# A change to a kernel

A Trainium2 kernel in raw Bass. Each change is traced through the code before it is run; then its result is given, and at the end why.

## The kernel

This version passes the check below. Parts that the changes do not touch are left out, as marked.

~~~python
from contextlib import ExitStack
import numpy as np
import concourse.bass as bass
from concourse import mybir
STAGES = 6
F32 = mybir.dt.float32
U32 = mybir.dt.uint32
BF16 = mybir.dt.bfloat16
F32R = mybir.dt.float32r
ALU = mybir.AluOpType
ACT = mybir.ActivationFunctionType
AX = mybir.AxisListType.X
B, T, D = 4, 512, 256
N = B * T
NT = N // 128
S = 1601
ST = 13
NH = 16
E = 8
HID = 1024
CAP = 512
TRASH = E * CAP
NTILE = (2 * N + E * 255) // 256
MW = 4 * HID + 8
class Flow:
    def __init__(self, sem):
        self.names = ("pe", "act", "dve", "pool", "sp")
        self.q = {e: [] for e in self.names}
        self.new_sem = sem
        self.sem = {e: sem("s_" + e) for e in self.names}
        self.count = {}
        self.waited = {e: {} for e in self.names}
    def wait(self, eng, toks):
        for t in toks:
            if t is None:
                continue
            if isinstance(t, list):
                self.wait(eng, t)
                continue
            key, val = t
            if self.waited[eng].get(key, 0) < val:
                self.waited[eng][key] = val
                self.q[eng].append((None, self.sem[key], val))
    def put(self, eng, fn, toks, inc=True):
        self.wait(eng, toks)
        if not inc:
            self.q[eng].append((fn, None, 0))
            return None
        self.count[eng] = self.count.get(eng, 0) + 1
        self.q[eng].append((fn, self.sem[eng], 1))
        return (eng, self.count[eng])
    def dma(self, eng, key, fn, toks):
        if key not in self.sem:
            self.sem[key] = self.new_sem(key)
        self.wait(eng, toks)
        self.count[key] = self.count.get(key, 0) + 16
        self.q[eng].append((fn, self.sem[key], 16))
        return (key, self.count[key])
    def last(self, *engs):
        return [(e, self.count[e]) for e in engs if self.count.get(e)]
    def fence(self):
        now = self.last(*self.sem)
        for e in self.names:
            self.wait(e, [t for t in now if t[0] != e])
    def play(self, name, eng):
        for fn, sem, val in self.q[name]:
            if fn is None:
                eng.wait_ge(sem, val)
            elif sem is None:
                fn(eng)
            else:
                fn(eng).then_inc(sem, val)
class Ring:
    def __init__(self, aps):
        self.aps = list(aps)
        self.free = [[] for _ in self.aps]
        self.n = 0
    def take(self):
        i = self.n % len(self.aps)
        self.n += 1
        return i, self.aps[i], self.free[i]
    def done(self, i, *toks):
        self.free[i] = list(toks)
def build(nc, d, out):
    with ExitStack() as ctx:
        def sem(name):
            return ctx.enter_context(nc.semaphore(name))
        fl = Flow(sem)
        psum = ctx.enter_context(nc.psum_tensor("psum", [128, 8, 512], F32))
        uid = [0]
        def alloc(c, shape, dt=F32, name="t"):
            uid[0] += 1
            return c.enter_context(nc.sbuf_tensor(f"{name}{uid[0]}", shape, dt))
        def mm(o, lhsT, rhs, start, stop, *w, inc=False):
            return fl.put("pe", lambda e: e.matmul(o, lhsT, rhs, start=start, stop=stop), w, inc)
        def tr(o, i, *w, inc=False):
            n = i.shape[0]
            return fl.put("pe", lambda e: e.transpose(o, i, ident[0:n, 0:n]), w, inc)
        def act(o, i, f, *w, bias=0.0, scale=1.0, accum=None):
            return fl.put("act", lambda e: e.activation(o, i, f, bias=bias, scale=scale, accum_out=accum), w)
        def tt(eng, o, a, b, op, *w):
            return fl.put(eng, lambda e: e.tensor_tensor(o, a, b, op), w)
        def ts(eng, o, a, s1, s2, op0, op1, *w):
            if op1 is None:
                return fl.put(eng, lambda e: e.tensor_scalar(o, a, s1, None, op0), w)
            return fl.put(eng, lambda e: e.tensor_scalar(o, a, s1, s2, op0, op1), w)
        def stt(o, a, s, b, op0, op1, *w):
            return fl.put("dve", lambda e: e.scalar_tensor_tensor(out=o, in0=a, scalar=s, in1=b, op0=op0, op1=op1), w)
        def copy(eng, o, i, *w):
            if eng == "act":
                return fl.put(eng, lambda e: e.copy(o, i), w)
            return fl.put(eng, lambda e: e.tensor_copy(o, i), w)
        def red(o, i, op, *w, negate=False):
            return fl.put("dve", lambda e: e.tensor_reduce(o, i, AX, op, negate=negate), w)
        def rcp(o, i, *w):
            return fl.put("dve", lambda e: e.reciprocal(o, i), w)
        def fill(eng, o, v, *w):
            return fl.put(eng, lambda e: e.memset(o, v), w)
        def load(key, o, i, *w, eng="sp"):
            return fl.dma(eng, key, lambda e: e.dma_start(o, i), w)
        ident = alloc(ctx, [128, 128])[:, :]
        eps = alloc(ctx, [128, 1])[:, :]
        one = alloc(ctx, [128, 1])[:, :]
        c0 = fill("pool", ident, 0.0)
        c1 = fill("pool", eps, 1e-5)
        c1 = fill("pool", one, 1.0)
        c2 = fl.put("pool", lambda e: e.affine_select(out=ident, in_=ident, compare_op=ALU.not_equal, fill=1.0,
                                                      base=0, pattern=[[-1, 128]], channel_multiplier=1), [c0])
        for e in ("pe", "act", "dve"):
            fl.wait(e, [c2, c1])
        X = alloc(ctx, [128, NT, D])
# ... lines 132 to 134 left out
        PVW = d["pv"].shape[1]
        PV = alloc(ctx, [128, PVW])
        pv_in = load("dpv", PV[:, :], d["pv"])
        for e in ("act", "dve", "pool"):
            fl.wait(e, [pv_in])
        def pv(name, n):
            o = d["pv_at"][name]
            return PV[:, o:o + n]
        def bc_load(c, name, n, key):
            o = d["bc_at"][name]
            t = alloc(c, [128, n], name="bc")
            tok = load(key, t[:, :], d["bc"][:, o:o + n].rearrange("a n -> (a n)").partition_broadcast(128))
            return t, tok
        x_ready = [[t] for t in x_in]
        def ln_stats(c, src, n, waits, wide=1, rows=None, name="st"):
            st = alloc(c, [128, n, 6 * wide], name=name)
            mv = alloc(c, [128, n, 2], name=name)
            sd = alloc(c, [128, n], name=name)
            rs = alloc(c, [128, n], name=name)
            return ln_stats_in(st, mv, sd, rs, src, n, waits, wide, rows)
        def ln_stats_in(st, mv, sd, rs, src, n, waits, wide=1, rows=None):
            toks = []
            pre = []
            if rows and min(rows) < 128:
                pre = [fill("dve", mv[:, :, :], 1.0, *waits)]
            for t in range(n):
                r = rows[t] if rows else 128
                a = src(t)
                w = a.shape[-1] // wide
                for k in range(wide):
                    s = fl.put("dve", lambda e, o=st[0:r, t, 6 * k:6 * k + 6], i=a[:, w * k:w * k + w]:
                               e.bn_stats(o, i), list(waits))
                toks.append((r, s))
            for t in range(n):
                r, s = toks[t]
                m = fl.put("dve", lambda e, o=mv[0:r, t, :], i=st[0:r, t, :]: e.bn_aggr(o, i), [s] + pre)
            q = act(sd[:, :], mv[:, :, 1], ACT.Sqrt, m, bias=eps)
            r = rcp(rs[:, :], sd[:, :], q)
            return mv, sd, rs, r
        def ln_apply(eng, o, i, mv, rs, t, *w, rows=128):
            return ts(eng, o, i, mv[0:rows, t, 0:1], rs[0:rows, t:t + 1], ALU.subtract, ALU.mult, *w)
        def ln_affine(o, i, mv, rs, t, g, b, *w, rows=128):
            v = stt(o, i, mv[0:rows, t, 0:1], g[0:rows, :], ALU.subtract, ALU.mult, *w)
            return stt(o, o, rs[0:rows, t:t + 1], b[0:rows, :], ALU.mult, ALU.add, v)
        DR = {}
        z_fill = {}
        zt = alloc(ctx, [128, 2, D], name="zt")
        def dram(name, shape):
            DR[name] = nc.dram_tensor(name, shape, F32, kind="Internal").ap()
            return DR[name]
        xst = [alloc(ctx, [128, 4, 6], name="xst"), alloc(ctx, [128, NT, 2], name="xmv"),
               alloc(ctx, [128, NT], name="xsd"), alloc(ctx, [128, NT], name="xrs")]
        xmv, xrs = xst[1], xst[3]
        def x_stats(b):
            g = slice(4 * b, 4 * b + 4)
            _, _, _, x_stat[b] = ln_stats_in(xst[0], xmv[:, g, :], xst[2][:, g], xrs[:, g],
                                             lambda t: X[:, 4 * b + t, :], 4, x_ready[b])
        x_stat = [None] * B
        for b in range(B):
            x_stats(b)
        def mamba(L, R, rms):
            with ExitStack() as c:
                inw = alloc(c, [128, 2, 1024], name="inw")
                xpw = alloc(c, [128, 4, R + 32], name="xpw")
                dtw = alloc(c, [R, 512], name="dtw")
                outw = alloc(c, [128, 4, D], name="outw")
                w_in = load(L + "w", inw[:, :, :], d[L + "inw"])
                w_in = load(L + "w", xpw[:, :, :], d[L + "xpw"])
                w_in = load(L + "w", dtw[:, :], d[L + "dtw"])
                w_in = load(L + "w", outw[:, :, :], d[L + "outw"])
                scr = dram(L + "scr", [B, 32, T])
                xn_r = Ring([alloc(c, [128, D], name="xn")[:, :] for _ in range(2)])
                hT_r = Ring([alloc(c, [128, 2, T], name="hT")])
                xs_r = Ring([alloc(c, [128, 4, T + 3], name="xs")])
                sz_r = Ring([alloc(c, [128, 4, T], name="sz") for _ in range(2)])
                xc_r = Ring([alloc(c, [128, 4, T], name="xc") for _ in range(2)])
                dt_r = Ring([alloc(c, [128, 4, T], name="dt") for _ in range(2)])
                u_r = Ring([alloc(c, [128, 4, T], name="u") for _ in range(2)])
                tmp_r = Ring([alloc(c, [128, 4, T], name="tmp")])
                xd_r = Ring([alloc(c, [R + 32, T], name="xd")])
                bc_r = Ring([alloc(c, [128, 2, 2, T], name="bcr") for _ in range(3)])
                a_r = Ring([alloc(c, [128, 4, T], name="a") for _ in range(2)])
                bu_r = Ring([alloc(c, [128, 4, T], name="bu") for _ in range(3)])
                A = alloc(c, [128, 64], name="A")
                banks = Ring([psum[:, 4 + i, :] for i in range(4)])
                y_free = [[] for _ in range(4)]
                for x in a_r.aps:
                    za = fill("pool", x[:, :, 0:1], 0.0)
                for x in xs_r.aps:
                    zp = fill("pool", x[:, :, 0:3], 0.0)
                a0 = act(A[:, :], pv(L + "A_log", 64), ACT.Exp)
                a1 = ts("dve", A[:, :], A[:, :], -1.0, None, ALU.mult, None, a0)
                mv, rs, r = xmv, xrs, list(x_stat)
                if rms:
                    t0 = alloc(c, [128, NT], name="rms")
                    rs = alloc(c, [128, NT], name="rms")
                    s0 = act(t0[:, :], mv[:, :, 1], ACT.Sqrt, r)
                    s1 = tt("dve", t0[:, :], t0[:, :], xrs[:, :], ALU.mult, s0)
                    s2 = ts("dve", t0[:, :], t0[:, :], 1e-5, None, ALU.add, None, s1)
                    s3 = rcp(t0[:, :], t0[:, :], s2)
                    r = tt("dve", rs[:, :], xrs[:, :], t0[:, :], ALU.mult, s3)
                def phase_a(b, st):
                    ih, hT, hfree = hT_r.take()
                    bk = [banks.take() for _ in range(2)]
                    rd = []
                    for t in range(4):
                        i, xn, fr = xn_r.take()
                        n0 = ln_apply("dve", xn, X[:, 4 * b + t, :], mv, rs, 4 * b + t, r, fr)
                        for k in range(2):
                            p = tr(bk[k][1][:, 128 * t:128 * t + 128], xn[:, 128 * k:128 * k + 128],
                                   n0, bk[k][2], inc=True)
                        xn_r.done(i, p)
                    yield
                    hr = []
                    for k in range(2):
                        if rms:
                            e0 = act(hT[:, k, :], bk[k][1], ACT.Identity, p, hfree, scale=pv(L + "nw", 2)[:, k:k + 1])
                        else:
                            e0 = act(hT[:, k, :], bk[k][1], ACT.Identity, p, hfree)
                        banks.done(bk[k][0], e0)
                        hr.append(e0)
                    yield
                    ix, xs, xfree = xs_r.take()
                    iz, sz, zfree = sz_r.take()
                    xr = []
                    for ob in range(8):
                        i, bank, fr = banks.take()
                        for k in range(2):
                            p = mm(bank, inw[:, k, 128 * ob:128 * ob + 128], hT[:, k, :], k == 0, k == 1,
                                   w_in, hr, fr, inc=(k == 1))
                        yield
                        if ob < 4:
                            e0 = copy("act", xs[:, ob, 3:T + 3], bank, p, xfree, zp)
                            xr.append(e0)
                        else:
                            e0 = act(sz[:, ob - 4, :], bank, ACT.Silu, p, zfree)
                        banks.done(i, e0)
                    hT_r.done(ih, p)
                    st["sz"] = (iz, sz, e0)
                    ic, xc, cfree = xc_r.take()
                    itm, tmp, tfree = tmp_r.take()
                    cw = pv(L + "cw", 16)
                    cb = pv(L + "cb", 4)
                    for ob in range(4):
                        v = ts("dve", tmp[:, ob, :], xs[:, ob, 0:T], cw[:, 4 * ob:4 * ob + 1], cb[:, ob:ob + 1],
                               ALU.mult, ALU.add, xr[ob], tfree)
                        for k in range(1, 4):
                            v = stt(tmp[:, ob, :], xs[:, ob, k:k + T], cw[:, 4 * ob + k:4 * ob + k + 1],
                                    tmp[:, ob, :], ALU.mult, ALU.add, v)
                        yield
                    xs_r.done(ix, v)
                    xca = act(xc[:, :, :], tmp[:, :, :], ACT.Silu, v, cfree)
                    st["xc"] = (ic, xc, xca)
                    yield
                    i, bank, fr = banks.take()
                    for k in range(4):
                        p = mm(bank[0:R + 32, :], xpw[:, k, :], xc[:, k, :], k == 0, k == 3, xca, fr, inc=(k == 3))
                    yield
                    ixd, xd, xdfree = xd_r.take()
                    e0 = copy("dve", xd[:, :], bank[0:R + 32, :], p, xdfree)
                    banks.done(i, e0)
                    st["bc"] = load(L + f"scr{b}", scr[b], xd[R:R + 32, :], e0)
                    yield
                    idt, dt, dfree = dt_r.take()
                    ms = []
                    for db in range(4):
                        i, bank, fr = banks.take()
                        p = mm(bank, dtw[:, 128 * db:128 * db + 128], xd[0:R, :], True, True, e0, fr, inc=True)
                        yield
                        bias = pv(L + "dtb", 4)[:, db:db + 1]
                        m0 = ts("dve", dt[:, db, :], bank, bias, 0.0, ALU.add, ALU.max, p, dfree)
                        ab = act(tmp[:, db, :], bank, ACT.Abs, p, xca, m0, bias=bias)
                        banks.done(i, m0, ab)
                        ms.append(m0)
                    xd_r.done(ixd, p, st["bc"])
                    e1 = act(tmp[:, :, :], tmp[:, :, :], ACT.Exp, ab, scale=-1.0)
                    e2 = act(tmp[:, :, :], tmp[:, :, :], ACT.Ln, e1, bias=one)
                    yield
                    dtk = tt("dve", dt[:, :, :], dt[:, :, :], tmp[:, :, :], ALU.add, e2, ms)
                    tmp_r.done(itm, dtk)
                    st["dt"] = (idt, dt, dtk)
                    iu, u, ufree = u_r.take()
                    ut = tt("dve", u[:, :, :], dt[:, :, :], xc[:, :, :], ALU.mult, dtk, xca, ufree)
                    st["u"] = (iu, u, ut)
                    yield
                def step(g):
                    return next(g, None)
                sts = [{} for _ in range(B)]
                for _ in phase_a(0, sts[0]):
                    pass
                def fetch(q):
                    b, g = q // 8, q % 8
                    i, bcs, fr = bc_r.take()
                    for j in range(2):
                        tk = load(L + f"bc{i}", bcs[:, j, :, :],
                                  scr[b, 16 * j + 2 * g:16 * j + 2 * g + 2, :].partition_broadcast(128),
                                  sts[b]["bc"], fr)
                    return i, bcs, tk
                fetched = {0: fetch(0), 1: fetch(1)}
                def row(q, j):
                    return fetched[q // 2][1][:, j, q % 2, :].unsqueeze(1).to_broadcast([128, 4, T])
                def decay_and_input(q):
                    b, n = q // 16, q % 16
                    idt, dt, dtt = sts[b]["dt"]
                    iu, u, ut = sts[b]["u"]
                    ia, a, fa = a_r.take()
                    for db in range(4):
                        ea = act(a[:, db, 1:T], dt[:, db, 1:T], ACT.Exp, dtt, a1, za, fa,
                                 scale=A[:, 16 * db + n:16 * db + n + 1])
                    ib, bu, fb = bu_r.take()
                    eb = tt("dve", bu[:, :, :], u[:, :, :], row(q, 0), ALU.mult, ut, fetched[q // 2][2], fb)
                    return ia, a, ea, ib, bu, eb
                ready = decay_and_input(0)
                for b in range(B):
                    st = sts[b]
                    nxt = phase_a(b + 1, sts[b + 1]) if b + 1 < B else iter(())
                    iz, sz, szt = st["sz"]
                    ic, xc, xct = st["xc"]
                    idt, dt, dtt = st["dt"]
                    iu, u, ut = st["u"]
                    for n in range(16):
                        q = 16 * b + n
                        ia, a, ea, ib, bu, eb = ready
                        if q % 2 == 0 and q // 2 + 2 < 8 * B:
                            if n // 2 + 2 == 8:
                                for _ in nxt:
                                    pass
                            fetched[q // 2 + 2] = fetch(q // 2 + 2)
                        if n == 15:
                            for _ in nxt:
                                pass
                        if q + 1 < 16 * B:
                            ready = decay_and_input(q + 1)
                        for _ in range(3):
                            step(nxt)
                        flat = bu[:, :, :].rearrange("p a n -> p (a n)")
                        if n == 8 and b:
                            x_stats(b - 1)
                        eh = fl.put("dve", lambda e, a=a[:, :, :].rearrange("p a n -> p (a n)"), f=flat:
                                    e.tensor_tensor_scan(f, a, f, 0.0, ALU.mult, ALU.add), [ea, eb])
                        a_r.done(ia, eh)
                        ec = tt("dve", bu[:, :, :], bu[:, :, :], row(q, 1), ALU.mult, eh)
                        for db in range(4):
                            ey = mm(psum[:, db, :], ident, bu[:, db, :], n == 0, n == 15, ec,
                                    y_free[db] if n == 0 else None, inc=(db == 3))
                        bu_r.done(ib, ey)
                        if q % 2 == 1:
                            bc_r.done(fetched[q // 2][0], ec)
                    dt_r.done(idt, ea)
                    ys = []
                    for db in range(4):
                        v = stt(u[:, db, :], xc[:, db, :], pv(L + "D", 4)[:, db:db + 1], psum[:, db, :],
                                ALU.mult, ALU.add, ey, eb, xct)
                        y_free[db] = [v]
                        ys.append(tt("dve", u[:, db, :], u[:, db, :], sz[:, db, :], ALU.mult, v, szt))
                    xc_r.done(ic, v)
                    sz_r.done(iz, ys[-1])
                    for t in range(4):
                        i, bank, fr = banks.take()
                        for db in range(4):
                            p = mm(bank[:, 0:D], u[:, db, 128 * t:128 * t + 128], outw[:, db, :], db == 0, db == 3,
                                   ys, fr, inc=(db == 3))
                        xt = tt("dve", X[:, 4 * b + t, :], X[:, 4 * b + t, :], bank[:, 0:D], ALU.add, p)
                        banks.done(i, xt)
                    u_r.done(iu, p)
                    x_ready[b] = [xt]
                x_stats(B - 1)
            fl.fence()
        def to_features(src, o, banks, waits, ofree, pe_w=()):
            bk = [banks.take() for _ in range(2)]
            for t in range(4):
                for k in range(2):
                    p = tr(bk[k][1][:, 128 * t:128 * t + 128], src(t)[:, 128 * k:128 * k + 128],
                           waits(t), bk[k][2], inc=(t == 3 and k == 1))
            e0 = copy("act", o[:, 0, :], bk[0][1], p, ofree)
            banks.done(bk[0][0], e0)
            e1 = copy("dve", o[:, 1, :], bk[1][1], p, ofree)
            banks.done(bk[1][0], e1)
            return p, [e0, e1]
        def xattn0():
            with ExitStack() as c:
                z0 = fill("pool", zt[:, :, :], 0.0)
                bufs = (("m0", TRASH + N, TRASH, TRASH + 1), ("m1", 256 * NTILE, 256 * NTILE, 256 * NTILE))
                for n, rows_, held, got in bufs:
                    dram(n + "buf", [rows_, D])
                    dram(n + "res", [got, D])
                def clear():
                    for n, rows_, held, got in bufs:
                        for k in range(held // 256):
                            z_fill[n + "buf"] = load(n + "z", DR[n + "buf"][256 * k:256 * k + 256, :]
                                                     .rearrange("(t p) c -> p t c", p=128), zt[:, :, :], z0)
                    z_fill["m0buf"] = load("m0z", DR["m0res"][TRASH:TRASH + 1, :], zt[0:1, 0, :], z0)
# ... lines 427 to 436 left out
                P = [alloc(c, [128, 8, D], name="P") for _ in range(B)]
# ... lines 438 to 440 left out
                rn_r = Ring([alloc(c, [128, 16], name="rn")[:, :] for _ in range(2)])
                kv_r = Ring([psum[:, 0:2, :], psum[:, 2:4, :]])
                t_bank = Ring([psum[:, 4 + i, :] for i in range(4)])
                def head_norm(ps, r, p, rel):
                    i, sq, fs = sq_r.take()
                    j, rn, fr = rn_r.take()
                    k, kn, fk = kn_r.take()
                    s0 = act(sq[0:r, :].rearrange("p (a n) -> p a n", a=2), ps[0:r], ACT.Square, p, fs)
                    s1 = red(rn[0:r, :], sq[0:r, :].rearrange("p (h j) -> p h j", h=16), ALU.add, s0, fr)
                    sq_r.done(i, s1)
                    s2 = act(rn[0:r, :], rn[0:r, :], ACT.Sqrt, s1)
                    s3 = ts("dve", rn[0:r, :], rn[0:r, :], 1e-12, None, ALU.max, None, s2)
                    s4 = rcp(rn[0:r, :], rn[0:r, :], s3)
                    s5 = tt("dve", kn[0:r, :].rearrange("p (h j) -> p h j", h=16),
                            ps[0:r].rearrange("p a (h j) -> p (a h) j", h=8),
                            rn[0:r, :].unsqueeze(2).to_broadcast([r, 16, 64]), ALU.mult, s4, fk)
                    rn_r.done(j, s5)
                    rel(s0, s5)
                    return k, kn, s5
                Q = alloc(c, [128, NT, D], name="Q")
# ... lines 461 to 464 left out
                def q_normed():
                    for b in range(B):
                        w = [ln_apply("dve", Q[:, t, :], X[:, t, :], xmv, xrs, t, x_stat[b]) for t in range(4 * b, 4 * b + 4)]
                        yield
                        g = slice(4 * b, 4 * b + 4)
                        _, _, _, r1[b] = ln_stats_in(q_st[0], mv1[:, g, :], q_st[2][:, g], rs1[:, g],
                                                     lambda t: Q[:, 4 * b + t, :], 4, w)
                        yield
                with ExitStack() as cc:
                    wk = alloc(cc, [128, 2, 1024], name="wk")
# ... lines 475 to 487 left out
                    ctx_d = d["ctx"]
                    kvr = Ring([psum[:, 4:6, :]])
                    tb = Ring([psum[:, 6, :], psum[:, 7, :]])
                    st_free = []
                    def ctx_load(b):
                        ib, cx, fc = cx_r.take()
                        tk = load(f"cx{ib}", cx[:, 0:12, :], ctx_d[b, 0:1536, :].rearrange("(t p) c -> p t c", p=128), fc)
                        tk = load(f"cx{ib}", cx[0:rows[12], 12, :], ctx_d[b, 1536:S, :], fc)
                        return ib, cx, tk
                    def normed(b, o):
                        ib, cx, tk = loaded[b]
                        st, mv, sd, rs = stb
                        o["v"] = vt = []
                        m = [fill("dve", mv[:, :, :], 1.0, st_free)]
                        for t in range(ST):
                            q = rows[t]
                            s = fl.put("dve", lambda e, o=st[0:q, t, :], i=cx[0:q, t, :]: e.bn_stats(o, i), [tk])
                            m.append(fl.put("dve", lambda e, o=mv[0:q, t, :], i=st[0:q, t, :]: e.bn_aggr(o, i), [s, m[0]]))
                            if t % 3 == 2:
                                yield
                        r = act(sd[:, :], mv[:, :, 1], ACT.Sqrt, m, bias=eps)
                        yield
                        r = rcp(rs[:, :], sd[:, :], r)
                        for t in range(ST):
                            q = rows[t]
                            vt.append(ln_affine(cx[0:q, t, :], cx[0:q, t, :], mv, rs, t, g1, b1, r, rows=q))
                            if t % 2 == 1:
                                yield
                        st_free[:] = [vt[-1]]
                    def heads_out(b, e0, e1):
                        for hp in range(8):
# ... lines 519 to 522 left out
                            gT_free[:] = [p]
                            v0 = copy("dve", mT[0:64, hp, 0:64], bank[0:64, 0:64], p, mT_free[hp])
                            v1 = copy("dve", mT[64:128, hp, 64:128], bank[64:128, 64:128], p)
                            tb.done(i, v0, v1)
                            yield
                            i, bank, fr = tb.take()
                            p = mm(bank[:, 0:D], mT[:, hp, :], wo[:, hp, :], True, True, v0, v1, fr, inc=True)
                            mT_free[hp] = [p]
                            P_ready[b] = copy("act", P[b][:, hp, :], bank[:, 0:D], p)
                            tb.done(i, P_ready[b])
                            yield
                    def k_tile(t):
                        q = rows[t]
# ... lines 536 to 539 left out
                        j, vnT, fv = vnT_r.take()
                        e0 = copy("act", vnT[:, :, 0:q], bank[:, 0:256].rearrange("p (k n) -> p k n", k=2)[:, :, 0:q], p, fv)
                        tb.done(i, e0)
                        next(other, None)
                        ik, ps, fk = kvr.take()
                        for h in range(2):
                            for k in range(2):
                                p = mm(ps[0:q, h, :], vnT[:, k, 0:q], wk[:, k, 512 * h:512 * h + 512], k == 0, k == 1,
                                       e0, w_k, fk, inc=(h == 1 and k == 1))
                        vnT_r.done(j, p)
                        return head_norm(ps, q, p, lambda *x: kvr.done(ik, *x))
                    def g_tile(t, kk):
                        q = rows[t]
                        jk, kn, tkn = kk
                        for f in range(2):
                            for h in range(2):
                                p = mm(psum[:, 2 * f + h, :], cx[0:q, t, 128 * f:128 * f + 128],
                                       kn[0:q, 512 * h:512 * h + 512], t == 0, t == ST - 1, tkn,
                                       g_free if t == 0 else None, inc=(f == 1 and h == 1))
                        kn_r.done(jk, p)
                        return p
# ... lines 561 to 565 left out
                    for _ in normed(0, cur_n):
                        pass
                    other = iter(())
                    for b in range(B):
                        ib, cx, tk = loaded[b]
                        vt = cur_n["v"]
                        nxt_n = {}
                        ahead = normed(b + 1, nxt_n) if b + 1 < B else q_normed()
                        prev = k_tile(0)
                        for t in range(1, ST):
                            cur = k_tile(t)
                            next(ahead, None)
                            g_tile(t - 1, prev)
                            next(other, None)
                            prev = cur
                        p = g_tile(ST - 1, prev)
                        for g in (ahead, other):
                            for _ in g:
                                pass
                        cur_n = nxt_n
                        cx_r.done(ib, p)
# ... lines 587 to 600 left out
                def q_rows(b):
                    iq, qn, fq = qn_r.take()
                    w = []
                    for t in range(4):
                        w.append(ln_affine(qn[:, t, :], Q[:, 4 * b + t, :], mv1, rs1, 4 * b + t, g1, b1, r1[b], fq))
                    it, qT, ft = qT_r.take()
                    p, ev = to_features(lambda t: qn[:, t, :], qT, t_bank, lambda t: w[t], ft)
                    qn_r.done(iq, p)
                    return it, qT, ev
# ... lines 610 to 637 left out
                def q_out(tt_, got):
                    ih, qh, ee = got
                    b = tt_ // 4
                    i, bank, fr = t_bank.take()
                    for hp in range(8):
                        p3 = mm(bank[:, 0:D], qh[:, hp, :], P[b][:, hp, :], hp == 0, hp == 7, ee, P_ready[b], fr,
                                inc=(hp == 7))
                    qh_r.done(ih, p3)
                    v = tt("dve", Q[:, tt_, :], Q[:, tt_, :], bank[:, 0:D], ALU.add, p3)
                    t_bank.done(i, v)
                    x2t[tt_] = tt("dve", Q[:, tt_, :], Q[:, tt_, :], bo[:, :], ALU.add, v)
# ... lines 649 to 663 left out
                def rows2(b):
                    iq, qn, fq = qn_r.take()
                    w = []
                    for t in range(4):
                        w.append(ln_affine(qn[:, t, :], Q[:, 4 * b + t, :], mv2, rs2, 4 * b + t, g2, b2, r2, fq))
                    return iq, qn, w
                def turned(got):
                    iq, qn, w = got
                    it, qT, ft = qT_r.take()
                    p, ev = to_features(lambda t: qn[:, t, :], qT, t_bank, lambda t: w[t], ft)
                    qn_r.done(iq, p)
                    return it, qT, ev
# ... lines 676 to 746 left out
        def ffn0():
            with ExitStack() as c:
# ... lines 749 to 760 left out
                XF = alloc(c, [128, NT, D], name="XF")
# ... lines 762 to 842 left out
                def first_in(e):
                    i, W1, f1 = W1r.take()
                    k, b1, f3 = b1r.take()
                    j, xe, f = xe_r.take()
                    tk = load(f"m0e{i}", W1[:, :, :], d["m0W1"][e], f1)
                    o = d["bc_at"]["m0b1"] + HID * e
                    tk = load(f"m0e{i}", b1[:, :], d["bc"][:, o:o + HID].rearrange("a n -> (a n)").partition_broadcast(128), f3)
                    tx = load(f"m0x{j}", xe[:, :, :], buf[CAP * e:CAP * e + CAP, :].rearrange("(t p) c -> p t c", p=128), f, sc)
                    return i, W1, b1, tk, j, xe, tx
                def second_in(e):
                    j, W2, f2 = W2r.take()
                    l, b2, f4 = b2r.take()
                    tk = load(f"m0f{j}", W2[:, :, :], d["m0W2"][e], f2)
                    o = d["bc_at"]["m0b2"] + D * e
                    tk = load(f"m0f{j}", b2[:, :], d["bc"][:, o:o + D].rearrange("a n -> (a n)").partition_broadcast(128), f4)
                    return j, W2, b2, tk
# ... lines 859 to 884 left out
                def hidden_norm(e, got):
                    ihn, hN, m = got
                    st, mv, sd, rs = stb_r[e % 2]
                    for t in range(4):
                        a = fl.put("dve", lambda q, o=mv[:, t, :], i=st[:, t, :]: q.bn_aggr(o, i), [m])
                    r = act(sd[:, :], mv[:, :, 1], ACT.Sqrt, a, bias=eps)
                    r = rcp(rs[:, :], sd[:, :], r)
                    return ihn, hN, [ln_apply("dve", hN[:, t, :], hN[:, t, :], mv, rs, t, r) for t in range(4)]
# ... lines 893 to 933 left out
                R = alloc(c, [128, NT, D], name="R")
# ... lines 935 to 951 left out
        def xattn1():
            with ExitStack() as c:
# ... lines 954 to 998 left out
                def ctx_in(b):
                    ic, cT, fc = cT_r.take()
                    return ic, cT, load(f"x1c{ic}", cT[:, :, :], d["x1ctxT"][b], fc)
                ctxs = [ctx_in(0)]
                def pre(b, st):
# ... lines 1004 to 1046 left out
                    for qt in range(4):
                        W = 128 * (qt + 1)
# ... lines 1049 to 1075 left out
                for b in range(B):
# ... lines 1077 to 1079 left out
                    def scores(g, j, kt):
                        W = T - 128 * kt
# ... lines 1082 to 1092 left out
                    def divide(g, j, iob, obk, po):
                        for i in range(2):
                            lo, to = 64 * i, 32 * (2 * j + i)
                            ism, sm, fsm = sm_r.take()
                            rr = rcp(sm[to:to + 16, :], obk[lo + 32:lo + 48, :], po, fsm)
                            on = tt("dve", oT[to:to + 16, g, :], obk[lo:lo + 16, :], sm[to:to + 16, :], ALU.mult, rr, fo)
                            sm_r.done(ism, on)
                        obank.done(iob, on)
                        return on
# ... lines 1102 to 1106 left out
                    for n, (g, j, kt) in enumerate(todo):
                        ip, pT, ex = cur
                        W = T - 128 * kt
# ... lines 1110 to 1141 left out
        def ffn1():
            with ExitStack() as c:
# ... lines 1144 to 1150 left out
                WS = alloc(c, [128, MW], name="WS")
                w_s = load("m1s", WS[:, :], d["m1W"][E])
                def parts(W):
                    return (W[:, 0:2048].rearrange("p (k n) -> p k n", k=2),
                            W[:, 2048:4096].rearrange("p (o n) -> p o n", o=8), W[:, 4096:4104])
                banks = Ring([psum[:, i, :] for i in range(4)])
                fT = alloc(c, [128, 2, N], name="fT")
                FN = alloc(c, [128, NT, D], name="FN")
# ... lines 1159 to 1173 left out
                def wide(a):
                    return a.unsqueeze(2).to_broadcast([128, NT, E])
# ... lines 1176 to 1275 left out
                def fetch(t):
                    i, W, f = W_r.take()
                    tk = fl.dma("sp", f"m1w{i}", lambda e, t=t, W=W: e.dma_start(
                        W[:, :], d["m1W"][bass.ds(e.value_load(tei[0:1, t:t + 1], min_val=0, max_val=E - 1), 1), :, :]
                        .rearrange("a p n -> (a p) n")), [te_t, f])
                    return i, W, tk
                def fetch_rows(t):
                    j, xe, f = xe_r.take()
                    tx = load(f"m1x{j}", xe[:, :, :], buf[256 * t:256 * t + 256, :].rearrange("(a p) c -> p a c", p=128), f, sc)
                    return j, xe, tx
# ... lines 1286 to 1352 left out
        def _(eng):
            fl.play("sp", eng)
        @block.gpsimd
        def _(eng):
            fl.play("pool", eng)
        @block.scalar
        def _(eng):
            fl.play("act", eng)
        @block.vector
        def _(eng):
            fl.play("dve", eng)
        @block.tensor
        def _(eng):
            fl.play("pe", eng)
def _rows(w):
    k, f = w.shape
    return np.ascontiguousarray(w.reshape(k // 128, 128, f).transpose(1, 0, 2))
def _cols(v):
    return v.reshape(-1, 128).T
# ... lines 1372 to 1385 left out
    for L, s, conv, dtb in (("A", "L0_attn_", i["L0_attn_conv_w"], "dt_proj_b"),
                            ("B", "L1_attn_", i["L1_attn_conv_w"].reshape(512, 4), "dt_b")):
# ... lines 1388 to 1406 left out
    def slots(w):
        r = np.zeros((w.shape[0], 16, 32), w.dtype)
        r[:, :, 0:16] = w.reshape(w.shape[0], 16, 16)
        return r.reshape(w.shape[0], 512)
# ... lines 1411 to 1437 left out
def kernel(**inputs):
    import concourse.bacc as _bacc
    from concourse.bass_utils import run_bass_kernel_spmd as _run
    arrays, at, bat = layout({k: np.asarray(v) for k, v in inputs.items()})
    nc = _bacc.Bacc("TRN2", target_bir_lowering=False, num_devices=1)
    d = {k: nc.dram_tensor("in_" + k, v.shape, mybir.dt.from_np(v.dtype), kind="ExternalInput").ap()
         for k, v in arrays.items()}
    d["pv_at"], d["bc_at"] = at, bat
    out = nc.dram_tensor("out_0", (B, T, D), F32, kind="ExternalOutput").ap()
    build(nc, d, out)
    r = _run(nc, [{"in_" + k: v for k, v in arrays.items()}], core_ids=[0])
    return r.results[0]["out_0"]
~~~

## The check

Each version is built for the chip and then run in the instruction-level simulator with its race detector on. The run must end, and the outputs must be finite and agree with the reference within bounds. A version can fail by a data race, a semaphore race, a deadlock, NaN or inf, wrong values, a read of memory that it has not written, or a refusal by the build. The simulator fills memory that was never written with NaN and refuses most reads of bytes that still belong to an earlier tile.

## Change 1, to the kernel above

~~~diff
--- before.py
+++ after.py
@@ -190,8 +190,7 @@
             _, _, _, x_stat[b] = ln_stats_in(xst[0], xmv[:, g, :], xst[2][:, g], xrs[:, g],
                                              lambda t: X[:, 4 * b + t, :], 4, x_ready[b])
         x_stat = [None] * B
-        for b in range(B):
-            x_stats(b)
+        x_stats(0)
         def mamba(L, R, rms):
             with ExitStack() as c:
                 inw = alloc(c, [128, 2, 1024], name="inw")
@@ -216,30 +215,42 @@
                 a_r = Ring([alloc(c, [128, 4, T], name="a") for _ in range(2)])
                 bu_r = Ring([alloc(c, [128, 4, T], name="bu") for _ in range(3)])
                 A = alloc(c, [128, 64], name="A")
-                banks = Ring([psum[:, 4 + i, :] for i in range(4)])
+                banks = Ring([psum[:, 5 + i, :] for i in range(3)])
+                p_bank = Ring([psum[:, 4, :]])
                 y_free = [[] for _ in range(4)]
+                dg = alloc(c, [128, 20, 128], name="dg")
+                for k in range(16):
+                    dgt = act(dg[:, k, :], ident, ACT.Identity, scale=pv(L + "cw", 16)[:, k:k + 1])
+                for k in range(4):
+                    dgt = act(dg[:, 16 + k, :], ident, ACT.Identity, scale=pv(L + "D", 4)[:, k:k + 1])
                 for x in a_r.aps:
                     za = fill("pool", x[:, :, 0:1], 0.0)
                 for x in xs_r.aps:
                     zp = fill("pool", x[:, :, 0:3], 0.0)
                 a0 = act(A[:, :], pv(L + "A_log", 64), ACT.Exp)
                 a1 = ts("dve", A[:, :], A[:, :], -1.0, None, ALU.mult, None, a0)
-                mv, rs, r = xmv, xrs, list(x_stat)
                 if rms:
                     t0 = alloc(c, [128, NT], name="rms")
                     rs = alloc(c, [128, NT], name="rms")
-                    s0 = act(t0[:, :], mv[:, :, 1], ACT.Sqrt, r)
-                    s1 = tt("dve", t0[:, :], t0[:, :], xrs[:, :], ALU.mult, s0)
-                    s2 = ts("dve", t0[:, :], t0[:, :], 1e-5, None, ALU.add, None, s1)
-                    s3 = rcp(t0[:, :], t0[:, :], s2)
-                    r = tt("dve", rs[:, :], xrs[:, :], t0[:, :], ALU.mult, s3)
+                else:
+                    rs = xrs
                 def phase_a(b, st):
+                    if x_stat[b] is None:
+                        x_stats(b)
+                    r = x_stat[b]
+                    if rms:
+                        w = slice(4 * b, 4 * b + 4)
+                        s0 = act(t0[:, w], xmv[:, w, 1], ACT.Sqrt, r)
+                        s1 = tt("dve", t0[:, w], t0[:, w], xrs[:, w], ALU.mult, s0)
+                        s2 = ts("dve", t0[:, w], t0[:, w], 1e-5, None, ALU.add, None, s1)
+                        s3 = rcp(t0[:, w], t0[:, w], s2)
+                        r = tt("dve", rs[:, w], xrs[:, w], t0[:, w], ALU.mult, s3)
                     ih, hT, hfree = hT_r.take()
                     bk = [banks.take() for _ in range(2)]
                     rd = []
                     for t in range(4):
                         i, xn, fr = xn_r.take()
-                        n0 = ln_apply("dve", xn, X[:, 4 * b + t, :], mv, rs, 4 * b + t, r, fr)
+                        n0 = ln_apply("dve", xn, X[:, 4 * b + t, :], xmv, rs, 4 * b + t, r, fr)
                         for k in range(2):
                             p = tr(bk[k][1][:, 128 * t:128 * t + 128], xn[:, 128 * k:128 * k + 128],
                                    n0, bk[k][2], inc=True)
@@ -255,43 +266,42 @@
                         hr.append(e0)
                     yield
                     ix, xs, xfree = xs_r.take()
-                    iz, sz, zfree = sz_r.take()
                     xr = []
-                    for ob in range(8):
+                    def into(ob):
                         i, bank, fr = banks.take()
                         for k in range(2):
                             p = mm(bank, inw[:, k, 128 * ob:128 * ob + 128], hT[:, k, :], k == 0, k == 1,
                                    w_in, hr, fr, inc=(k == 1))
+                        return i, bank, p
+                    for ob in range(4):
+                        i, bank, p = into(ob)
                         yield
-                        if ob < 4:
-                            e0 = copy("act", xs[:, ob, 3:T + 3], bank, p, xfree, zp)
-                            xr.append(e0)
-                        else:
-                            e0 = act(sz[:, ob - 4, :], bank, ACT.Silu, p, zfree)
+                        yield
+                        e0 = copy("act", xs[:, ob, 3:T + 3], bank, p, xfree, zp)
+                        xr.append(e0)
                         banks.done(i, e0)
-                    hT_r.done(ih, p)
-                    st["sz"] = (iz, sz, e0)
                     ic, xc, cfree = xc_r.take()
                     itm, tmp, tfree = tmp_r.take()
-                    cw = pv(L + "cw", 16)
                     cb = pv(L + "cb", 4)
                     for ob in range(4):
-                        v = ts("dve", tmp[:, ob, :], xs[:, ob, 0:T], cw[:, 4 * ob:4 * ob + 1], cb[:, ob:ob + 1],
-                               ALU.mult, ALU.add, xr[ob], tfree)
-                        for k in range(1, 4):
-                            v = stt(tmp[:, ob, :], xs[:, ob, k:k + T], cw[:, 4 * ob + k:4 * ob + k + 1],
-                                    tmp[:, ob, :], ALU.mult, ALU.add, v)
-                        yield
-                    xs_r.done(ix, v)
-                    xca = act(xc[:, :, :], tmp[:, :, :], ACT.Silu, v, cfree)
+                        i, bank, fr = banks.take()
+                        for k in range(4):
+                            p = mm(bank, dg[:, 4 * ob + k, :], xs[:, ob, k:k + T], k == 0, k == 3, xr[ob], dgt, fr,
+                                   inc=(k == 3))
+                        for _ in range(3):
+                            yield
+                        xca = act(xc[:, ob, :], bank, ACT.Silu, p, cfree, bias=cb[:, ob:ob + 1])
+                        banks.done(i, xca)
+                    xs_r.done(ix, p)
                     st["xc"] = (ic, xc, xca)
                     yield
                     i, bank, fr = banks.take()
                     for k in range(4):
                         p = mm(bank[0:R + 32, :], xpw[:, k, :], xc[:, k, :], k == 0, k == 3, xca, fr, inc=(k == 3))
-                    yield
+                    for _ in range(3):
+                        yield
                     ixd, xd, xdfree = xd_r.take()
-                    e0 = copy("dve", xd[:, :], bank[0:R + 32, :], p, xdfree)
+                    e0 = copy("act", xd[:, :], bank[0:R + 32, :], p, xdfree)
                     banks.done(i, e0)
                     st["bc"] = load(L + f"scr{b}", scr[b], xd[R:R + 32, :], e0)
                     yield
@@ -301,15 +311,17 @@
                         i, bank, fr = banks.take()
                         p = mm(bank, dtw[:, 128 * db:128 * db + 128], xd[0:R, :], True, True, e0, fr, inc=True)
                         yield
+                        yield
                         bias = pv(L + "dtb", 4)[:, db:db + 1]
-                        m0 = ts("dve", dt[:, db, :], bank, bias, 0.0, ALU.add, ALU.max, p, dfree)
-                        ab = act(tmp[:, db, :], bank, ACT.Abs, p, xca, m0, bias=bias)
-                        banks.done(i, m0, ab)
+                        m0 = act(dt[:, db, :], bank, ACT.Relu, p, dfree, bias=bias)
+                        ab = act(tmp[:, db, :], bank, ACT.Abs, p, tfree, bias=bias)
+                        banks.done(i, ab)
                         ms.append(m0)
                     xd_r.done(ixd, p, st["bc"])
                     e1 = act(tmp[:, :, :], tmp[:, :, :], ACT.Exp, ab, scale=-1.0)
                     e2 = act(tmp[:, :, :], tmp[:, :, :], ACT.Ln, e1, bias=one)
-                    yield
+                    for _ in range(3):
+                        yield
                     dtk = tt("dve", dt[:, :, :], dt[:, :, :], tmp[:, :, :], ALU.add, e2, ms)
                     tmp_r.done(itm, dtk)
                     st["dt"] = (idt, dt, dtk)
@@ -317,11 +329,23 @@
                     ut = tt("dve", u[:, :, :], dt[:, :, :], xc[:, :, :], ALU.mult, dtk, xca, ufree)
                     st["u"] = (iu, u, ut)
                     yield
+                    iz, sz, zfree = sz_r.take()
+                    for ob in range(4, 8):
+                        i, bank, p = into(ob)
+                        yield
+                        yield
+                        e0 = act(sz[:, ob - 4, :], bank, ACT.Silu, p, zfree)
+                        banks.done(i, e0)
+                    hT_r.done(ih, p)
+                    st["sz"] = (iz, sz, e0)
                 def step(g):
                     return next(g, None)
+                def until(name, g, st):
+                    while name not in st:
+                        next(g)
                 sts = [{} for _ in range(B)]
-                for _ in phase_a(0, sts[0]):
-                    pass
+                first = phase_a(0, sts[0])
+                until("u", first, sts[0])
                 def fetch(q):
                     b, g = q // 8, q % 8
                     i, bcs, fr = bc_r.take()
@@ -344,61 +368,82 @@
                     ib, bu, fb = bu_r.take()
                     eb = tt("dve", bu[:, :, :], u[:, :, :], row(q, 0), ALU.mult, ut, fetched[q // 2][2], fb)
                     return ia, a, ea, ib, bu, eb
+                def gated(b, ey, eb):
+                    iu, u, ut = sts[b]["u"]
+                    iz, sz, szt = sts[b]["sz"]
+                    ys = []
+                    for db in range(4):
+                        v = tt("dve", u[:, db, :], psum[:, db, :], sz[:, db, :], ALU.mult, ey, eb, szt)
+                        y_free[db] = [v]
+                        ys.append(v)
+                    sz_r.done(iz, ys[-1])
+                    return ys
+                def project(b, ys, p_bank):
+                    iu, u, ut = sts[b]["u"]
+                    for t in range(4):
+                        i, bank, fr = p_bank.take()
+                        for db in range(4):
+                            p = mm(bank[:, 0:D], u[:, db, 128 * t:128 * t + 128], outw[:, db, :], db == 0, db == 3,
+                                   ys, fr, inc=(db == 3))
+                        yield
+                        yield
+                        xt = tt("dve", X[:, 4 * b + t, :], X[:, 4 * b + t, :], bank[:, 0:D], ALU.add, p)
+                        p_bank.done(i, xt)
+                    u_r.done(iu, p)
+                    x_ready[b] = [xt]
+                    yield
+                    yield
+                    x_stats(b)
                 ready = decay_and_input(0)
+                for _ in first:
+                    pass
+                past = None
                 for b in range(B):
                     st = sts[b]
                     nxt = phase_a(b + 1, sts[b + 1]) if b + 1 < B else iter(())
-                    iz, sz, szt = st["sz"]
-                    ic, xc, xct = st["xc"]
-                    idt, dt, dtt = st["dt"]
-                    iu, u, ut = st["u"]
+                    out_g = iter(())
                     for n in range(16):
                         q = 16 * b + n
                         ia, a, ea, ib, bu, eb = ready
                         if q % 2 == 0 and q // 2 + 2 < 8 * B:
                             if n // 2 + 2 == 8:
-                                for _ in nxt:
-                                    pass
+                                until("bc", nxt, sts[b + 1])
                             fetched[q // 2 + 2] = fetch(q // 2 + 2)
-                        if n == 15:
-                            for _ in nxt:
-                                pass
+                        if n == 15 and b + 1 < B:
+                            until("u", nxt, sts[b + 1])
                         if q + 1 < 16 * B:
                             ready = decay_and_input(q + 1)
-                        for _ in range(3):
-                            step(nxt)
+                        step(nxt if n else iter(()))
                         flat = bu[:, :, :].rearrange("p a n -> p (a n)")
-                        if n == 8 and b:
-                            x_stats(b - 1)
                         eh = fl.put("dve", lambda e, a=a[:, :, :].rearrange("p a n -> p (a n)"), f=flat:
                                     e.tensor_tensor_scan(f, a, f, 0.0, ALU.mult, ALU.add), [ea, eb])
                         a_r.done(ia, eh)
+                        if past:
+                            out_g = project(b - 1, gated(b - 1, *past), p_bank)
+                            past = None
+                        step(nxt)
+                        step(out_g)
                         ec = tt("dve", bu[:, :, :], bu[:, :, :], row(q, 1), ALU.mult, eh)
                         for db in range(4):
                             ey = mm(psum[:, db, :], ident, bu[:, db, :], n == 0, n == 15, ec,
                                     y_free[db] if n == 0 else None, inc=(db == 3))
                         bu_r.done(ib, ey)
+                        if n == 1:
+                            ic, xc, xct = st["xc"]
+                            for db in range(4):
+                                ex = mm(psum[:, db, :], dg[:, 16 + db, :], xc[:, db, :], False, False, xct, dgt,
+                                        inc=(db == 3))
+                            xc_r.done(ic, ex)
                         if q % 2 == 1:
                             bc_r.done(fetched[q // 2][0], ec)
-                    dt_r.done(idt, ea)
-                    ys = []
-                    for db in range(4):
-                        v = stt(u[:, db, :], xc[:, db, :], pv(L + "D", 4)[:, db:db + 1], psum[:, db, :],
-                                ALU.mult, ALU.add, ey, eb, xct)
-                        y_free[db] = [v]
-                        ys.append(tt("dve", u[:, db, :], u[:, db, :], sz[:, db, :], ALU.mult, v, szt))
-                    xc_r.done(ic, v)
-                    sz_r.done(iz, ys[-1])
-                    for t in range(4):
-                        i, bank, fr = banks.take()
-                        for db in range(4):
-                            p = mm(bank[:, 0:D], u[:, db, 128 * t:128 * t + 128], outw[:, db, :], db == 0, db == 3,
-                                   ys, fr, inc=(db == 3))
-                        xt = tt("dve", X[:, 4 * b + t, :], X[:, 4 * b + t, :], bank[:, 0:D], ALU.add, p)
-                        banks.done(i, xt)
-                    u_r.done(iu, p)
-                    x_ready[b] = [xt]
-                x_stats(B - 1)
+                        step(nxt)
+                    for g in (out_g, nxt):
+                        for _ in g:
+                            pass
+                    dt_r.done(st["dt"][0], ea)
+                    past = ey, eb
+                for _ in project(B - 1, gated(B - 1, *past), banks):
+                    pass
             fl.fence()
         def to_features(src, o, banks, waits, ofree, pe_w=()):
             bk = [banks.take() for _ in range(2)]
~~~

### Trace

1. Hunks in order.
   - The initial `x_stats` loop shrinks to `x_stats(0)`.
   - `banks` becomes PSUM 5..7 and `p_bank` is bank 4. A new `dg` [128,20,128] holds diagonals of `cw` and `D`.
   - Stats and the rms scale move into `phase_a`, per batch.
   - The conv moves from DVE to PE through `dg`, with Silu read from PSUM. The xd copy and the dt Relu move to ACT.
   - The z half moves to the end of `phase_a`, and more yields appear.
   - `until`, `gated` and `project` are new. The output of batch b is delayed into batch b+1, and the D term becomes a matmul at `n == 1`.

2. Space.
   - With R = 16, the mamba tiles through `A` sum as follows. Weights are 8192+768+2048+4096, xn 2048, hT 4096 and xs 8240. sz, xc, dt and u take 4·16384, tmp 8192 and xd 2048. bc takes 24576, a 16384, bu 24576 and A 256. The sum is 171056 bytes.
   - `dg` adds 10240, giving 181296.
   - The printed globals (ident, X, eps, one, zt, xst) add about 19300, for roughly 200600 plus PV.
   - The usable size is about 212992, so some 12 KB remain for PV. The columns named for it are tens to a few hundred. It fits, unless the unprinted PV is very wide.

3. Is `dg` right, and written before it is read?
   - ACT fills it from `ident` with a per-partition scale. ACT has already waited on c2 and `pv_in`.
   - PE waits on `dgt`, the last of 20 ACT tokens on a strict FIFO engine.
   - diag(w).T @ xs gives w[p]·xs[p, k:k+T], and index `4 * ob + k` matches the old `cw` column. The bias `cb` enters inside Silu. The values agree with the old chain.
   - Columns 0:3 of xs come from the pool. The ACT copy waits on `zp` and PE waits on `xr[ob]`, so the chain covers them.

4. Stats. Could `x_stat[b]` be None at a use?
   - In the first mamba, `phase_a(b)` tests for None and calls `x_stats(b)`, waiting on the load token in `x_ready[b]`. Later, `project` ends with `x_stats(b)` for every batch, including the last.
   - `xst[0]` is shared, but DVE's `rcp` waits on the Sqrt, which waits on `m`, the last bn_aggr, before the next batch's bn_stats. `xst[2][:, g]` is a slice per batch, and the Sqrt waits on `m`.
   - In the rms path, `t0[:, w]` and `rs[:, w]` are written per group before `ln_apply` waits on `r`. In the other branch `rs = xrs`. Every column is written first.

5. PSUM ring of three.
   - `phase_a` holds two banks for the transposes and calls `done` on both before `into` takes another. From there it takes one bank at a time and calls `done` before the next take.
   - `phase_a(b+1)` is created only after `phase_a(b)` is drained, so `banks` never has two live users.
   - `project` uses bank 4 while interleaved. Only the last call uses `banks`, after everything is drained. Each bank's next matmul waits on its last reader. Both dt readers are now ACT, so `banks.done(i, ab)` covers `m0` through FIFO order.

6. Does `u_r` release slot b before batch b+2 takes it? There are two slots.
   - `project(b)` starts at n=0 of batch b+1 and is stepped once per n. Eight yields precede `u_r.done`, so that call runs at n=8.
   - Yields in `phase_a` before the u take: 1+1, then 8 (into), 12 (conv), 1, 3, 1, 8 (dt) and 3, which is 38. The take is in the 39th step.
   - Steps available: 2 at n=0 and 3 per later n, so 38 by the end of n=12 and 39 at n=13. `until("bc", ...)` at n=12 needs only 27.
   - 13 is later than 8, so `ufree` holds the real PE token.
   - `sz_r` is released by `gated` at n=0 and taken after u. `xc_r.done(ic, ex)` is at n=1 of batch b, with reuse a batch later.

7. dt is now written by ACT, while DVE reads it for `ut`. The release token is only `ea`, an ACT token. Could ACT overwrite dt under `ut`?
   - Slot b is rewritten during batch b+1. By then ACT's `ea` instructions have waited on `fa`, the scan tokens `eh` of batch b, which carry DVE counts later than `ut`. The order holds.
   - The same waits cover ACT writing xc after `ut` has read it, and `ex` covers PE's reads.
   - tmp: `ab` waits on `tfree`, the previous `dtk`. The conv no longer uses tmp.
   - xd: the ACT copy waits on `xdfree`, PE's last read plus the scratch store.
   - hT: its release moves to after `into(7)`, and the next `phase_a` takes it after that.

8. The delayed output. `past = ey, eb` holds the n=15 tokens, because `ready` was unpacked at the top of that trip.
   - At n=0 of the next batch, `gated` waits on `ey`, reads banks 0..3 and sets `y_free[db]`. The n=0 matmuls, emitted after it, wait on those lists. So PE does not overwrite a bank before the DVE read of it has completed.
   - `gated` has one PSUM input and one SBUF input on DVE, which is legal.
   - It overwrites u[b] after `eb`, the last u reader, while batch b+1 uses the other u slot. `project` on PE waits on `ys`.

9. D term: `start=False` at n=1, after the n=0 matmuls with start over the same 512 columns. The Trainium skill says a matmul without `first_mm` adds where the bit is set, and the n=0 write set it. n=15 comes later, so `ey` also covers `ex`, since matmuls complete in order. Then (sum + D·xc)·sz equals the old expression.

10. Generators and hangs.
    - `until("u", first, ...)` returns before `fetch(0)` and `decay_and_input(0)`, and `first` is then drained, so `sts[0]["sz"]` exists.
    - At n=12 of the last batch, q//2+2 = 32 is not below 32, so `until` is skipped. At n=15 the test `b + 1 < B` guards it.
    - Every wait names a token put earlier, so the queues can always follow emission order.
    - `x_stats(b)` from `project` runs at n=10 or in the drain, and the fence closes the scope.

11. Weighing. No fault was found. The riskiest new access is ACT's Relu into `dt`, whose listed release omits the DVE reader. It is closed by `za, fa` in `decay_and_input`, where `fa` is `eh`. The residual risks are the unseen PV width and unprinted users of `x_stat`. The forecast is that the version should end cleanly with correct values.

Verdict before the run: it passes the check (chance of passing: 87 in 100).

### Result

The version passed the check.

## Why change 1 passed

A near version failed with a data race:

~~~text
PsumBankConflict: PSUM bank conflict (core 0): PE WRITE(psum) and the earlier DVE READ(psum) both use PSUM bank 4, partitions 0-31, and nothing orders them: the earlier instruction is DVE instruction #165 and engine PE is only synchronized with DVE instructions through #162.
Prior Instruction I-1025 : DVE TensorTensor out=[dt.float32@t4_set:[[4096, 128], [1, 256]]] in=[dt.float32@t4_set:[[4096, 128], [1, 256]], dt.float32@psum_set+2048:[[4096, 128], [1, 256]]] op=AluOpType.add  update:S[s_dve]++1
[cut]
~~~

From that version to this one (the hunks that bear on the fault; 11 others are left out):

~~~diff
--- before.py
+++ after.py
@@ -217,6 +216,12 @@
                 bu_r = Ring([alloc(c, [128, 4, T], name="bu") for _ in range(3)])
                 A = alloc(c, [128, 64], name="A")
-                banks = Ring([psum[:, 4 + i, :] for i in range(4)])
+                banks = Ring([psum[:, 5 + i, :] for i in range(3)])
+                p_bank = Ring([psum[:, 4, :]])
                 y_free = [[] for _ in range(4)]
+                dg = alloc(c, [128, 20, 128], name="dg")
+                for k in range(16):
+                    dgt = act(dg[:, k, :], ident, ACT.Identity, scale=pv(L + "cw", 16)[:, k:k + 1])
+                for k in range(4):
+                    dgt = act(dg[:, 16 + k, :], ident, ACT.Identity, scale=pv(L + "D", 4)[:, k:k + 1])
                 for x in a_r.aps:
                     za = fill("pool", x[:, :, 0:1], 0.0)
@@ -351,18 +372,15 @@
                     iu, u, ut = sts[b]["u"]
                     iz, sz, szt = sts[b]["sz"]
-                    ic, xc, xct = sts[b]["xc"]
                     ys = []
                     for db in range(4):
-                        v = stt(u[:, db, :], xc[:, db, :], pv(L + "D", 4)[:, db:db + 1], psum[:, db, :],
-                                ALU.mult, ALU.add, ey, eb, xct)
+                        v = tt("dve", u[:, db, :], psum[:, db, :], sz[:, db, :], ALU.mult, ey, eb, szt)
                         y_free[db] = [v]
-                        ys.append(tt("dve", u[:, db, :], u[:, db, :], sz[:, db, :], ALU.mult, v, szt))
-                    xc_r.done(ic, v)
+                        ys.append(v)
                     sz_r.done(iz, ys[-1])
                     return ys
-                def project(b, ys):
+                def project(b, ys, p_bank):
                     iu, u, ut = sts[b]["u"]
                     for t in range(4):
-                        i, bank, fr = banks.take()
+                        i, bank, fr = p_bank.take()
                         for db in range(4):
                             p = mm(bank[:, 0:D], u[:, db, 128 * t:128 * t + 128], outw[:, db, :], db == 0, db == 3,
@@ -371,5 +389,5 @@
                         yield
                         xt = tt("dve", X[:, 4 * b + t, :], X[:, 4 * b + t, :], bank[:, 0:D], ALU.add, p)
-                        banks.done(i, xt)
+                        p_bank.done(i, xt)
                     u_r.done(iu, p)
                     x_ready[b] = [xt]
@@ -402,5 +420,5 @@
                         a_r.done(ia, eh)
                         if past:
-                            out_g = project(b - 1, gated(b - 1, *past))
+                            out_g = project(b - 1, gated(b - 1, *past), p_bank)
                             past = None
                         step(nxt)
~~~

The easiest place to break is a PSUM bank held by `project` across its two `yield`s while `phase_a` runs in between. `Ring.take` returns `self.free[i]` as it stands, even if the earlier holder has not yet called `done`, and `done` overwrites that list. A ring shared by two interleaved generators can therefore wrap onto a held bank.

The near version did share one: `banks = Ring([psum[:, 4 + i, :] for i in range(4)])`, with `i, bank, fr = banks.take()` in `project`. Its message names a DVE add into a [128, 256] slice that reads `psum_set+2048`. At 512 elements a bank that is bank 4, and `t4` with rows of 4096 elements is `X`, the fourth `alloc`, so the read is the `xt` add. PE was synchronized only through DVE #162, while the read was #165. Which PE write it met is not printed; likely a `phase_a` matmul or transpose that reused the slot.

Here `p_bank = Ring([psum[:, 4, :]])` has one user during interleaving. Each take after the first follows `p_bank.done(i, xt)`, so the next projection matmul waits on `xt`. `banks` covers banks 5 to 7, and `phase_a` is its only user until the last `project(B - 1, ..., banks)`, which runs after everything is drained. The ring rule comes from the code; the conflict comes from the message.

On a chip. No chip run of this version is shown, and a pass in the simulator leaves that open.

The trace in hindsight. Step 5 decided it: one live user per ring, with bank 4 kept for `project`. Step 6's counts hold on a recount: 1+1+8+12+1+3+1+8+3 = 38 yields before the `u` take, 2 steps at n=0 and 3 after, so step 39 falls at n=13, while `u_r.done` runs at n=8. Step 2's sum of 171056 plus 10240 also holds, but it assumed R = 16 and left PV's width open. The pass settles that the build fits. The closing step picked the `Relu` into `dt` as the riskiest access; the near version's run shows the shared ring failing, a risk step 5 had already closed.

To carry over. When a change suspends a generator between taking a PSUM bank and recording its release, check that no other interleaved code takes from the same ring meanwhile, since this `Ring` neither blocks on a held slot nor keeps both release tokens.
